# A change to a kernel

A Trainium2 kernel in raw Bass. Each change is traced through the code before it is run; then its result is given, and at the end why.

## The inputs

From the reference program:

~~~python
kernel_name = 'mk_gnn_ffn_d4_gnn_r32_9fc779'
~~~

The reference program's inputs, by name, type and shape:

~~~text
x: float32 [3125, 256]
src: int32 [50000]
dst: int32 [50000]
L0_gnn_W: float32 [4, 64, 256]
L0_gnn_attn: float32 [4, 128]
L0_ffn_gate_w: float32 [256, 8]
L0_ffn_gate_b: float32 [8]
L0_ffn_w1: float32 [8, 256, 1024]
L0_ffn_b1: float32 [8, 1024]
L0_ffn_w2: float32 [8, 1024, 256]
L0_ffn_b2: float32 [8, 256]
L1_gnn_W1: float32 [256, 256]
L1_gnn_b1: float32 [256]
L1_gnn_W2: float32 [256, 256]
L1_gnn_b2: float32 [256]
L1_gnn_wa1: float32 [256]
L1_gnn_ba1: float32 [1]
L1_gnn_wa2: float32 [256]
L1_gnn_ba2: float32 [1]
L1_ffn_Wg: float32 [8, 256]
L1_ffn_bg: float32 [8]
L1_ffn_W1: float32 [8, 1024, 256]
L1_ffn_b1: float32 [8, 1024]
L1_ffn_W2: float32 [8, 256, 1024]
L1_ffn_b2: float32 [8, 256]
L2_gnn_W: float32 [256, 256]
L2_gnn_b: float32 [256]
L2_ffn_gamma: float32 [256]
L2_ffn_beta: float32 [256]
L2_ffn_Wr: float32 [256, 8]
L2_ffn_br: float32 [8]
L2_ffn_W1: float32 [8, 256, 512]
L2_ffn_b1: float32 [8, 512]
L2_ffn_W2: float32 [8, 512, 256]
L2_ffn_b2: float32 [8, 256]
L3_gnn_w1: float32 [256, 256]
L3_gnn_b1: float32 [256]
L3_gnn_gamma: float32 [256]
L3_gnn_beta: float32 [256]
L3_gnn_w2: float32 [256, 256]
L3_gnn_b2: float32 [256]
L3_gnn_w_gcn: float32 [256, 256]
L3_gnn_b_gcn: float32 [256]
L3_ffn_Wg: float32 [256, 8]
L3_ffn_bg: float32 [8]
L3_ffn_W1: float32 [8, 256, 512]
L3_ffn_b1: float32 [8, 512]
L3_ffn_W2: float32 [8, 512, 256]
L3_ffn_b2: float32 [8, 256]
~~~

## The kernel

This version passes the check below. Parts that the changes do not touch are left out, as marked.

~~~python
from contextlib import ExitStack
import concourse.bass as bass
import concourse.mybir as mybir
ALU = mybir.AluOpType
ACT = mybir.ActivationFunctionType
AX = mybir.AxisListType.X
F32 = mybir.dt.float32
I32 = mybir.dt.int32
N = 3125
P = 128
T = -(-N // P)
NP = T * P
LAST = N - (T - 1) * P
U = 5
G = T // U
D = 256
H = D // 128
EDGES = 50000
HEADS = 4
HD = D // HEADS
EXPERTS = 8
# ... lines 22 to 29 left out
RANGES = [(0, 13, [4, 3, 3, 3]), (13, 12, [3, 3, 3, 3])]
class Phase:
# ... lines 32 to 35 left out
    def sb(self, name, shape, dt=F32):
        return self.ctx.enter_context(self.nc.sbuf_tensor(f"{self.name}_{name}", shape, dt))
    def ps(self, name, shape=(128, 512)):
        return self.ctx.enter_context(self.nc.psum_tensor(f"{self.name}_{name}", list(shape), F32))
    def sem(self, name):
        s = self.nc.alloc_semaphore(f"{self.name}_{name}")
        self.sems.append(s)
        return s
# ... lines 44 to 48 left out
def turns(eng, body, last=G):
    body(0)
    with eng.Fori(1, last - 1) as g:
        body(g)
    body(last - 1)
def ago(g, k, n):
    return (g, k - n) if k >= n else (g - 1, k - n + U)
def bcast(row, parts):
    return bass.AP(tensor=row.tensor, offset=row.offset, ap=[[0, parts]] + [list(x) for x in row.ap])
class Kernel:
    def __init__(self, nc, inp, out):
        self.nc, self.inp, self.out = nc, inp, out
        self.ctx = ExitStack()
        def dram(name, shape):
            return nc.dram_tensor(name, shape, F32, kind="Internal").ap()
        self.adj = dram("adj", [NP, NP])
        self.adjT = dram("adjT", [NP, NP])
        self.xres = dram("xres", [NP + SLOTS, D])
# ... lines 67 to 73 stand in the diff
        self.ident = sb("ident", [128, 128])
        self.norm = sb("norm", [P, T])
        self.norm_self = sb("norm_self", [P, T])
# ... lines 77 to 85 left out
        self.a_src = sb("a_src", [P, HEADS, T])
# ... lines 87 to 93 left out
def tiles_of(x):
    return x.rearrange("(t p) d -> p t d", p=P)
def constants(K):
    nc = K.nc
    with Phase(nc, "const") as ph:
        dumped = ph.sb("dumped", [SLOTS, 2, D])
        made, written = ph.sem("made"), ph.sem("written")
        with nc.Block() as block:
            @block.sync
            def _(e):
                e.dma_start(K.xres[0:N, :].rearrange("n d -> (n d)").rearrange("(a b) -> a b", a=P), K.inp["x"].rearrange("n d -> (n d)").rearrange("(a b) -> a b", a=P)).then_inc(written, 16)
                e.wait_ge(made, 1)
                e.dma_start(K.xres[N:NP, :], dumped[0:NP - N, 0, :]).then_inc(written, 16)
                e.dma_start(K.xres[NP:NP + SLOTS, :], dumped[:, 1, :]).then_inc(written, 16)
                e.wait_ge(written, 48)
            @block.gpsimd
            def _(e):
                approx = dict(allow_small_or_imprecise_dtypes=True)
# ... lines 112 to 117 left out
                e.affine_select(out=K.real[:], in_=K.real[:], compare_op=ALU.is_ge, fill=0.0, base=N - 1,
                                pattern=[[-P, T], [0, EXPERTS]], channel_multiplier=-1)
                e.affine_select(out=K.ident[:], in_=K.ident[:], compare_op=ALU.not_equal, fill=1.0, base=0,
                                pattern=[[-1, 128]], channel_multiplier=1)
                e.affine_select(out=K.upto[:], in_=K.upto[:], compare_op=ALU.is_ge, fill=0.0, base=0,
                                pattern=[[1, P]], channel_multiplier=-1)
# ... lines 124 to 128 left out
class Chain:
    def __init__(self, eng, sem):
        self.eng, self.sem, self.n = eng, sem, 0
    def __call__(self, ins):
        self.n += 1
        ins.then_inc(self.sem, 1)
    def settle(self):
        self.eng.wait_ge(self.sem, self.n)
def node_stats(e, link, x, st, mean, rstd, sq, diff, power, x_in=None):
# ... lines 138 to 151 left out
    link(e.scalar_tensor_tensor(out=rstd[:], in0=sq[:], scalar=0.25, in1=rstd[:], op0=ALU.mult, op1=ALU.add))
# ... lines 153 to 155 left out
    asked, given, n = power
# ... lines 157 to 169 left out
    asked, given, n = power
# ... lines 171 to 175 left out
def project(K, layer, w, M, bias, finish_steps):
    nc = K.nc
    with Phase(nc, f"proj{layer}") as ph:
# ... lines 179 to 193 left out
        x_in, w_in = [ph.sem(f"x_in{g}") for g in range(G)], ph.sem("w_in")
        xn_made, turned, xT_made, y_sum, y_made, step = (ph.sem(n) for n in ("xn_made", "turned", "xT_made", "y_sum", "y_made", "step"))
        finished, row_turned, row_made, stored, tile_done = (ph.sem(n) for n in ("finished", "row_turned", "row_made", "stored", "tile_done"))
        base = {}
        power = (ph.sem("var_ready"), ph.sem("rstd_ready"), 1)
        with nc.Block() as block:
# ... lines 200 to 241 left out
                def body(g):
                    for k in range(U):
                        t, s = g * U + k, SLOT[k]
                        e.wait_ge(xn_made, t + 1)
                        if not (isinstance(t, int) and t < 3):
                            e.wait_ge(xT_made, t - BACK[k] + 1)
                        for h in range(H):
                            ins = e.transpose(xT_ps[s][:, h * P:(h + 1) * P], xn[:, k, h * 128:(h + 1) * 128], K.ident[0:P, 0:P])
                        ins.then_inc(turned, 1)
                        if not (isinstance(t, int) and t < 1):
                            product(*ago(g, k, 1))
# ... lines 253 to 259 left out
            def _(e):
                root_of(e, power, sq, rstd)
                def body(g):
                    for k in range(U):
                        t = g * U + k
                        s = SLOT[k]
                        e.wait_ge(turned, t + 1)
                        if not (isinstance(t, int) and t < 3):
                            e.wait_ge(y_sum, t - BACK[k] + 1)
                        e.copy(xT[:, s, :, :].rearrange("p h n -> p (h n)"), xT_ps[s][:, 0:H * P]).then_inc(xT_made, 1)
                turns(e, body)
            @block.vector
            def _(e):
# ... lines 273 to 300 left out
                added = ph.sem("added") if F.get("add_xn") else None
                def body(g):
                    for k in range(U):
                        normalise(g, k)
                        if not (isinstance(g, int) and g * U + k < 2):
                            collect(*ago(g, k, 2))
# ... lines 307 to 314 left out
                else:
                    F["finish"](e, link, y)
                    link.settle()
                e.sem_inc(finished, 1)
                if F.get("rows"):
                    src, cols = F["rows"]
                    e.wait_ge(row_turned, 1)
                    e.tensor_copy(F["rows_sb"][0:cols, :], row_ps[0][0:cols, 0:P]).then_inc(row_made, 1)
# ... lines 323 to 333 stand in the diff
                                         att[:, i:i + 1, :].broadcast_to([P, T, HD]), ALU.mult))
                link.settle()
# ... lines 336 to 347 stand in the diff
    project(K, 0, K.inp["L0_W"], D, None, steps)
EP = 125
ETILES = EDGES // EP
PAIRS = ETILES // 2
ROWS = 100
SHIFT = N // 2
def edge_ranges(K):
    nc = K.nc
    with Phase(nc, "rng") as ph:
        raw = ph.sb("raw", [ROWS, 2, 4 * EP], I32)
        val = ph.sb("val", [ROWS, 2, 4 * EP])
        low, high = ph.sb("low", [ROWS, 2]), ph.sb("high", [ROWS, 2])
        number = ph.sb("number", [ROWS, 2, 2])
        tile_low = ph.sb("tile_low", [ROWS, T])
        m1, m2 = ph.sb("m1", [ROWS, 2, T]), ph.sb("m2", [ROWS, 2, T])
# ... lines 363 to 372 stand in the diff
            @block.sync
# ... lines 374 to 379 stand in the diff
                e.iota(number[:, 0, :], pattern=[[1, 2]], base=1, channel_multiplier=2, **approx).then_inc(made, 1)
                e.iota(number[:, 1, :], pattern=[[-1, 2]], base=PAIRS, channel_multiplier=-2, **approx).then_inc(made, 1)
                e.iota(tile_low[:], pattern=[[P, T]], base=0, channel_multiplier=0, **approx).then_inc(made, 1)
            @block.tensor
            def _(e):
                e.wait_ge(valued, 2)
                for i in range(2):
# ... lines 387 to 392 stand in the diff
                e.wait_ge(edged, 1)
                for i in range(2):
                    e.transpose(fl[0:1, i * T:(i + 1) * T], edge[:, i:i + 1], K.ident[0:T, 0:T]).then_inc(turned3, 1)
            @block.vector
            def _(e):
                link = Chain(e, step)
                def do(ins):
                    link(ins)
                    link.settle()
                e.wait_ge(loaded, 32)
                for i in range(2):
                    e.tensor_copy(val[:, i, :], raw[:, i, :]).then_inc(valued, 1)
                e.wait_ge(valued, 2)
                e.wait_ge(made, 3)
# ... lines 407 to 412 stand in the diff
                do(e.tensor_tensor(m1[:], m1[:], m2[:], ALU.mult))
                for i in range(2):
                    for m in range(2):
                        do(e.tensor_scalar(m2[:, m, :], m1[:, m, :], number[:, i, m:m + 1], None, ALU.mult))
                    do(e.tensor_tensor(ends[:, i, :], m2[:, 0, :], m2[:, 1, :], ALU.max))
                e.sem_inc(ended, 1)
                for i, into in enumerate((K.src_col, K.dst_col)):
# ... lines 420 to 425 stand in the diff
                e.sem_inc(edged, 1)
                e.wait_ge(turned3, 2)
                end, start, many, run, neg = (flat[:, i, :] for i in range(5))
                do(e.memset(one[:], 1.0))
                do(e.tensor_scalar(end, fl[0:1, 0:T], 1.0, None, ALU.max))
                do(e.tensor_scalar(start, fl[0:1, T:2 * T], -1.0, float(PAIRS), ALU.mult, ALU.add))
# ... lines 432 to 439 left out
def count_edges(K):
# ... lines 441 to 444 left out
    with Phase(nc, "cnt") as ph:
        nodes16 = ph.sb("nodes16", [EP, NP], mybir.dt.float16)
        zero = ph.sb("zero", [EP, 512], BF16)
        hot_src = ph.sb("hot_src", [EP, 4, NP], BF16)
        hot_dst = ph.sb("hot_dst", [EP, 4, P], BF16)
        cnt_sb = ph.sb("counts", [P, 3, NP])
        strip = ph.sb("strip", [P, 2, T, P])
        a_row = ph.sb("a_row", [P, HEADS, NP])
        gone = ph.sb("gone", [P, NP])
        junk = ph.sb("junk", [P, 2, NP])
        far = ph.sb("far", [P, 1])
        top = ph.sb("top", [P, HEADS, T])
# ... lines 457 to 472 stand in the diff
        SL2, BK2 = [0, 1, 0, 1, 0], [1, 2, 2, 2, 2]
        def range_of(e, j):
            both = e.value_load(K.range_i[0:1, 0, bass.ds(j, 1)], min_val=0, max_val=256 * PAIRS + PAIRS - 1)
            earlier = e.value_load(K.range_i[0:1, 1, bass.ds(j, 1)], min_val=0, max_val=PAIRS * T)
            return both & 255, both >> 8, earlier
        def pairs_of(e, of_tile, body):
            start, many, earlier = of_tile
            with e.Fori(0, many) as q:
                body((start + q).with_bounds(min_val=0, max_val=PAIRS - 1), earlier + q)
        with nc.Block() as block:
            @block.gpsimd
            def _(e):
                e.iota(nodes16[:], pattern=[[1, NP]], base=-SHIFT, channel_multiplier=0, allow_small_or_imprecise_dtypes=True).then_inc(numbered, 1)
            @block.sync
            def _(e):
                for h in range(HEADS):
                    e.dma_start(a_row[:, h, :], bcast(K.rows_a[h], P)).then_inc(a_in, 16)
                def keep_strip(g, k):
                    j = g * U + k
                    e.wait_ge(stripped, NB * (j + 1))
                    e.sem_inc(seen, 1)
                    e.dma_start(adj3[:, :, bass.ds(j * P, P)], strip[:, SL2[k], :, :]).then_inc(laid[k], 16)
                def body(g):
                    for k in range(U):
                        j = g * U + k
                        e.wait_ge(copied, NB * (j + 1))
                        e.sem_inc(seen, 1)
                        e.dma_start(K.adjT[bass.ds(j * P, P), :], cnt_sb[:, SLOT[k], :]).then_inc(kept[k], 16)
                        if not (isinstance(j, int) and j == 0):
# ... lines 502 to 511 stand in the diff
            @block.tensor
            def _(e):
                e.sem_inc(used, 4)
                e.wait_ge(zeroed, 1)
# ... lines 516 to 526 left out
                def body(g):
# ... lines 528 to 531 left out
                    for k in range(U):
# ... lines 533 to 538 left out
                        def pair(i, c):
                            for s in range(2):
                                e.wait_ge(hot, 2 * c + s + 1)
                                at = bass.ds(2 * (c % 2) + s, 1)
                                for b in range(NB):
                                    n = widths[b] * P
                                    ins = e.matmul(ps[b][0:P, 0:n], hot_dst[:, at, :].rearrange("p a d -> p (a d)"),
                                                   hot_src[:, at, 4 * b * P:4 * b * P + n].rearrange("p a d -> p (a d)"), start=False, stop=False, skip_group_check=True)
                                ins.then_inc(used, 1)
                        pairs_of(e, ahead[k], pair)
                        e.matmul(ps[0][0:P, 0:P], zero[:, 0:P], zero[:, 0:P], start=False, stop=True, skip_group_check=True).then_inc(counted, 1)
                        if not (isinstance(j, int) and j == 0):
                            turn_back(*ago(g, k, 1), fetch)
                        else:
                            fetch()
# ... lines 554 to 561 stand in the diff
                e.wait_ge(zeroed, 2)
                def strip_free(g, k):
                    kb, gb = (k - BK2[k]) % U, g if k - BK2[k] >= 0 else g - 1
                    if not (isinstance(g, int) and g == 0 and k < 2):
                        e.wait_ge(laid[kb], 16 * gb + 16)
                def copy_strip(g, k, b):
                    e.wait_ge(turned, NB * (g * U + k) + b + 1)
                    e.copy(strip[:, SL2[k], 4 * b:4 * b + widths[b], :].rearrange("p t d -> p (t d)"), back[0:P, 0:widths[b] * P]).then_inc(stripped, 1)
                def body(g):
                    for k in range(U):
                        j = g * U + k
                        kb, gb = (k - BACK[k]) % U, g if k - BACK[k] >= 0 else g - 1
                        if not (isinstance(j, int) and j < 3):
                            e.wait_ge(top_made, HEADS * (j - BACK[k] + 1))
                            e.wait_ge(turned, NB * (j - BACK[k] + 1))
                            e.wait_ge(kept[kb], 16 * gb + 16)
                        first = isinstance(j, int) and j == 0
# ... lines 579 to 581 left out
                        for b in range(NB):
                            e.activation(cnt_sb[:, SLOT[k], 4 * b * P:4 * b * P + widths[b] * P], ps[b][0:P, 0:widths[b] * P],
                                         ACT.Copy, accum_out=degp[:, bass.ds(j, 1), b]).then_inc(copied, 1)
# ... lines 585 to 597 left out
            def _(e):
# ... lines 599 to 618 left out
                def body(g):
# ... lines 620 to 623 left out
                    for k in range(U):
                        j = g * U + k
                        def pair(i, c):
                            for s in range(2):
                                e.wait_ge(used, 2 * c + s + 1)
                                at, into = bass.ds(2 * i + s, 1), bass.ds(2 * (c % 2) + s, 1)
                                e.tensor_scalar(hot_dst[:, into, :].rearrange("p a d -> p (a d)"), nodes16[:, bass.ds(j * P, P)], K.dst_col[:, at], None, ALU.is_equal)
                                e.tensor_scalar(hot_src[:, into, :].rearrange("p a d -> p (a d)"), nodes16[:], K.src_col[:, at], None, ALU.is_equal).then_inc(hot, 1)
# ... lines 632 to 648 left out
                link.settle()
                link(e.tensor_tensor(bm[:, 0, :, :], K.b_dst[:], m[:], ALU.subtract))
                link(e.scalar_tensor_tensor(out=bm[:, 1, :, :], in0=K.b_dst[:], scalar=0.01, in1=m[:], op0=ALU.mult, op1=ALU.subtract))
                link.settle()
                e.sem_inc(ready, 1)
                link(e.tensor_scalar(K.norm[:], K.deg[:], 1.0, None, ALU.max))
                link(e.tensor_scalar(K.norm_self[:], K.deg[:], 1.0, None, ALU.add))
# ... lines 656 to 665 stand in the diff
                link.settle()
def aggregate(K, layer, passes, matrix, M, feat_cols, weigh=None, scale=None):
    nc = K.nc
    F32R = mybir.dt.float32r
    attention, sigmoid = weigh == "attention", weigh == "sigmoid"
    WMAX = 13 * P
    with Phase(nc, f"agg{layer}") as ph:
        block_sb = ph.sb("block", [P, U, WMAX])
        feat = ph.sb("feat", [P, U, 2 * M])
        if not weigh:
# ... lines 676 to 678 left out
            split, counts_made = ph.sem("split"), ph.sem("counts_made")
        if weigh:
            wgt = ph.sb("wgt", [P, 3, 2 if attention else 1, WMAX])
        if attention:
            low = ph.sb("low", [P, 3, 2, WMAX])
            rows = ph.sb("rows", [P, 2, 2, 2, WMAX])
# ... lines 685 to 687 left out
        if sigmoid:
            rows = ph.sb("rows", [P, 2, 1, WMAX])
# ... lines 690 to 692 left out
        ps = [ph.ps(f"p{i}") for i in range(8)]
        block_in = [ph.sem(f"block_in{k}") for k in range(U)]
        rows_in = [ph.sem(f"rows_in{i}") for i in range(2)]
        x_in, stored = ph.sem("x_in"), ph.sem("stored")
        half_used = ph.sem("half_used")
        used, copied, tiled, x_made, rows_used = (ph.sem(n) for n in ("used", "copied", "tiled", "x_made", "rows_used"))
        exp_made, max_made, w_made, step = (ph.sem(n) for n in ("exp_made", "max_made", "w_made", "step"))
# ... lines 700 to 702 left out
        def geometry(q):
            first, count, chunks = RANGES[passes[q][0]]
# ... lines 705 to 708 left out
        def x_rows(q):
            first, count, _ = geometry(q)
            v = tiles_of(K.xres[0:NP, :])[:, first:first + count, :]
            return v[:, :, passes[q][1] * xw:(passes[q][1] + 1) * xw] if attention else v
        with nc.Block() as block:
# ... lines 714 to 734 left out
                    def body(g):
                        for k in range(U):
                            t = g * U + k
                            i = q * T + t
                            if not (isinstance(i, int) and i < U):
                                e.wait_ge(used, i - U + 1)
                            e.dma_start(block_sb[:, k, 0:sum(chunks)], matrix[bass.ds(t * P, P), first * P:first * P + sum(chunks)]).then_inc(block_in[k], 16)
                            e.dma_start(feat[:, k, :], K.feat[bass.ds(t * P, P), fc:fc + 2 * M]).then_inc(block_in[k], 16)
# ... lines 743 to 816 left out
                def body(g):
                    for k in range(U):
                        block_of(q * T + g * U + k, g, k)
                        if q > 0 and k == 0 and isinstance(g, int) and g == 0:
                            evacuate(q - 1)
# ... lines 822 to 867 left out
            def _(e):
# ... lines 869 to 903 left out
                for q in range(len(passes)):
                    n = geometry(q)[1] * P
                    def weigh_block(i, g, k):
                        s = SLOT[k]
                        if attention:
                            for a in range(2):
                                e.wait_ge(exp_made, 2 * (NW * i + a) + 2)
                                e.tensor_tensor(wgt[:, s, a, 0:n], wgt[:, s, a, 0:n], low[:, s, a, 0:n], ALU.max).then_inc(max_made, 1)
# ... lines 912 to 916 left out
                        else:
                            e.wait_ge(block_in[k], 32 * (q * G + g) + 32)
                            e.wait_ge(exp_made, i + 1)
                            e.tensor_tensor(wgt[:, s, 0, 0:n], wgt[:, s, 0, 0:n], block_sb[:, k, 0:n], ALU.mult).then_inc(w_made, 1)
                    def split_features(i, g, k):
                        s = SLOT[k]
                        e.wait_ge(block_in[k], 32 * (q * G + g) + 32)
                        if not (isinstance(i, int) and i < 3):
                            e.wait_ge(used, i - BACK[k] + 1)
                        e.tensor_scalar(top12[:, s, :].bitcast(I32), feat[:, k, :].bitcast(I32), -4096, None, ALU.bitwise_and).then_inc(split, 1)
                        e.wait_ge(split, 3 * i + 1)
# ... lines 928 to 943 stand in the diff
        sums = ph.sb("sums", [P, 2, U])
        leaky, dotted, passed = ph.sem("leaky"), ph.sem("dotted"), ph.sem("passed")
# ... lines 946 to 948 left out
        rows = ph.sb("rows", [T, P])
        def tile(e, t, k, o, y, done):
            e.scalar_tensor_tensor(out=o, in0=o, scalar=0.2, in1=o, op0=ALU.mult, op1=ALU.max).then_inc(leaky, 1)
            e.wait_ge(leaky, t + 1)
            e.sem_inc(passed, 1)
# ... lines 954 to 956 left out
            for i, into in enumerate((a1, K.a2)):
                e.tensor_scalar(into[:, bass.ds(t, 1)], sums[:, i, k:k + 1], ba[:, i:i + 1], None, ALU.add).then_inc(done, 1)
            e.tensor_copy(y[:, bass.ds(t, 1), :].rearrange("p a d -> p (a d)"), o[:, D:2 * D]).then_inc(done, 1)
        return dict(
# ... lines 961 to 963 left out
            stores=lambda x, y: [(tiles_of(K.feat)[:, :, 0:D], y), (tiles_of(K.xres[0:NP, :]), x)],
            rows=(a1[:], T), rows_sb=rows,
# ... lines 966 to 972 left out
        return dict(tile=tile, tile_steps=1, stores=lambda x, y: [(tiles_of(K.feat)[:, :, 0:D], y)])
# ... lines 974 to 994 left out
        x_in = [ph.sem(f"x_in{g}") for g in range(G)]
        w_in, stored = ph.sem("w_in"), ph.sem("stored")
        asked, given, step = ph.sem("asked"), ph.sem("given"), ph.sem("step")
        xn_made, turned, xT_made, summed, h1_made, affine, relu_made, h2_made, y_made, finished = (
            ph.sem(n) for n in ("xn_made", "turned", "xT_made", "summed", "h1_made", "affine", "relu_made", "h2_made", "y_made", "finished"))
# ... lines 1000 to 1002 left out
            def _(e):
                load_x(e, K, x, x_in)
                e.dma_start(w[:], K.inp["L3_W"]).then_inc(w_in, 16)
                e.dma_start(par[:], K.inp["L3_par"]).then_inc(w_in, 16)
                e.dma_start(bg[:], bcast(K.inp["L3_gnn_b_gcn"], P)).then_inc(w_in, 16)
                for g in range(G):
                    of = slice(g * U, (g + 1) * U)
                    e.wait_ge(finished, U * (g + 1))
                    e.dma_start(tiles_of(K.feat)[:, of, 0:D], y[:, of, :]).then_inc(stored, 16)
                    e.dma_start(tiles_of(K.xres[0:NP, :])[:, of, :], x[:, of, :]).then_inc(stored, 16)
                e.wait_ge(stored, 32 * G)
# ... lines 1014 to 1050 left out
                def copy(g):
                    for k in range(U):
                        t = g * U + k
                        e.wait_ge(turned, t + 1)
                        e.copy(xT[:, :, bass.ds(t * P, P)], xT_ps[SLOT[k]][:, 0:H * P].rearrange("p (h n) -> p h n", h=H)).then_inc(xT_made, 1)
# ... lines 1056 to 1128 left out
    first = layer == 0
# ... lines 1130 to 1158 left out
        lg_ps, in_tile, tile_sum, table = (ph.ps(n) for n in ("lg_ps", "in_tile", "tile_sum", "table"))
        x_in = [ph.sem(f"x_in{g}") for g in range(G)]
        w_in, stored, asked, given, step = (ph.sem(n) for n in ("w_in", "stored", "asked", "given", "step"))
        xn_made, turned, xT_made, scored, exp_asked, exp_made, oh_made, ranked, hot_made, tabled = (
            ph.sem(n) for n in ("xn_made", "turned", "xT_made", "scored", "exp_asked", "exp_made", "oh_made", "ranked", "hot_made", "tabled"))
# ... lines 1164 to 1167 left out
            def _(e):
                load_x(e, K, x, x_in)
                e.dma_start(gw[:], K.inp[f"L{layer}_gate"]).then_inc(w_in, 16)
                e.dma_start(gb[:], bcast(K.inp[{0: "L0_ffn_gate_b", 1: "L1_ffn_bg", 2: "L2_ffn_br", 3: "L3_ffn_bg"}[layer]], P)).then_inc(w_in, 16)
                if pre:
                    e.dma_start(gain[:, 0, :], bcast(K.inp["L2_ffn_gamma"], P)).then_inc(w_in, 16)
                    e.dma_start(gain[:, 1, :], bcast(K.inp["L2_ffn_beta"], P)).then_inc(w_in, 16)
                w_load(e)
                e.wait_ge(xn_made, T)
                e.dma_start(tiles_of(K.xn), x[:]).then_inc(stored, 16)
                e.wait_ge(stored, 16)
            def score(e, t):
                e.wait_ge(xT_made, t + 1)
                for h in range(H):
                    ins = e.matmul(lg_ps[0:P, t * E:(t + 1) * E], xT[:, t % 3, h, :], gw[:, h, :], start=h == 0, stop=h == H - 1)
                ins.then_inc(scored, 1)
# ... lines 1184 to 1223 left out
                def do(ins):
                    link(ins)
                    link.settle()
# ... lines 1227 to 1343 left out
def experts(K, layer, choices, F, func):
# ... lines 1345 to 1350 left out
    first = layer == 0
    inp = K.inp
    with Phase(nc, f"ffn{layer}") as outer:
# ... lines 1354 to 1365 left out
        with Phase(nc, f"blk{layer}") as ph:
# ... lines 1367 to 1382 left out
            passed = ph.sem("passed")
            h_sum, h_biased, h_act, h_turned, hT_copied, y_sum, y_biased, y_made, guard = (
                ph.sem(n) for n in ("h_sum", "h_biased", "h_act", "h_turned", "hT_copied", "y_sum", "y_biased", "y_made", "guard"))
            def late(v, n=1):
                return not isinstance(v, int) or v >= n
# ... lines 1388 to 1392 left out
            with nc.Block() as block:
                @block.sync
                def _(e):
                    e.dma_start(b1[:].rearrange("p e f -> p (e f)"), bcast(inp[bnames + "1"].rearrange("e f -> (e f)"), 128)).then_inc(b1_in, 16)
# ... lines 1397 to 1505 left out
                def _(e):
# ... lines 1507 to 1519 left out
                    def body(g):
                        of = experts_of(e, g)
                        for s in range(B4):
# ... lines 1523 to 1548 left out
                            e.sem_inc(passed, 1)
                            for i in range(3):
                                ins = e.copy_predicated(y[:, s, :], bad[:, i, :], fill[:, i, :])
                                if i < 2:
                                    ins.then_inc(guard, 1)
                                    e.wait_ge(guard, gd + 5 + i)
                                    e.sem_inc(passed, 1)
                                else:
                                    ins.then_inc(y_made, 1)
                            e.sem_inc(guard, 1)
                    loop(e, body)
def finish(K):
    nc = K.nc
    with Phase(nc, "out") as ph:
        written = ph.sem("written")
        with nc.Block() as block:
            @block.sync
            def _(e):
# ... lines 1567 to 1573 stand in the diff
    project_norm, gather_norm,
    lambda K: experts(K, 2, 2, 512, ACT.Gelu),
    project_mlp, gather_gcn,
# ... lines 1577 to 1579 left out
    K = Kernel(nc, inp, out)
# ... lines 1581 to 1620 left out
~~~

## The check

Each version is built for the chip and then run in the instruction-level simulator with its race detector on. The run must end, and the outputs must be finite and agree with the reference within bounds. A version can fail by a data race, a semaphore race, a deadlock, NaN or inf, wrong values, a read of memory that it has not written, or a refusal by the build. The simulator fills memory that was never written with NaN and refuses most reads of bytes that still belong to an earlier tile.

## Change 1, to the kernel above

~~~diff
--- before.py
+++ after.py
@@ -67,7 +67,7 @@
         self.xn = dram("xn", [NP, D])
         self.feat = dram("feat", [NP, HEADS * (HD + 1)])
         self.rows_a = dram("rows_a", [HEADS, NP])
-        self.rows_bm = dram("rows_bm", [2 * HEADS, NP])
+        self.dst_row = nc.dram_tensor("dst_row", [100, 500], mybir.dt.float16, kind="Internal").ap()
         self.row_a1 = dram("row_a1", [1, NP])
         def sb(name, shape, dt=F32):
             return self.ctx.enter_context(nc.sbuf_tensor(name, shape, dt))
@@ -323,11 +323,10 @@
 def project_attention(K):
     def steps(K, ph):
         tmp = ph.sb("tmp", [P, T, D])
-        feat = ph.sb("feat", [P, T, HEADS, HD + 1])
+        feat = ph.sb("feat", [P, T, HEADS * (HD + 1)])
         att = ph.sb("att", [P, 2, HD])
         rows = ph.sb("rows", [HEADS * T, P])
         def finish(e, link, y):
-            link(e.memset(feat[:, :, :, HD:HD + 1], 1.0))
             for i, into in enumerate((K.a_src, K.b_dst)):
                 for h in range(HEADS):
                     link(e.tensor_tensor(tmp[:, :, h * HD:(h + 1) * HD], y[:, :, h * HD:(h + 1) * HD],
@@ -336,12 +335,12 @@
                 for h in range(HEADS):
                     link(e.tensor_reduce(into[:, h, :], tmp[:, :, h * HD:(h + 1) * HD], AX, ALU.add))
                 link.settle()
-            for h in range(HEADS):
-                link(e.tensor_copy(feat[:, :, h, 0:HD], y[:, :, h * HD:(h + 1) * HD]))
+            link(e.tensor_copy(feat[:, :, 0:D], y[:]))
+            link(e.tensor_copy(feat[:, :, D:D + HEADS].rearrange("p t h -> p h t"), K.a_src[:]))
         return dict(
             loads=[(att[:], bcast(K.inp["L0_gnn_attn"][0:1, :].rearrange("a (i d) -> (a i) d", i=2), P))],
             finish=finish,
-            stores=lambda x, y: [(tiles_of(K.feat), feat[:].rearrange("p t h d -> p t (h d)"))],
+            stores=lambda x, y: [(tiles_of(K.feat), feat[:])],
             rows=(K.a_src[:].rearrange("p h t -> p (h t)"), HEADS * T), rows_sb=rows,
             row_stores=[(K.rows_a.rearrange("h (t p) -> (h t) p", p=P), rows[:])],
         )
@@ -363,10 +362,17 @@
         ends = ph.sb("ends", [ROWS, 2, T])
         edge = ph.sb("edge", [T, 2])
         flat = ph.sb("flat", [1, 5, T])
+        val16 = ph.sb("val16", [ROWS, 4 * EP], mybir.dt.float16)
+        win = ph.sb("win", [ROWS, 2])
+        win_n = ph.sb("win_n", [ROWS, 2], I32)
+        line = ph.sb("line", [1, 4, ROWS])
+        one_w = ph.sb("one_w", [1, ROWS])
         one = ph.sb("one", [1, T])
         tp = [ph.ps(f"tp{i}") for i in range(2)]
         er = [ph.ps(f"er{i}") for i in range(2)]
         fl = ph.ps("fl")
+        wl = ph.ps("wl")
+        rowed, row_stored, windowed, turned4 = (ph.sem(n) for n in ("rowed", "row_stored", "windowed", "turned4"))
         loaded, made, valued, turned, step, ended, turned2, edged, turned3 = (
             ph.sem(n) for n in ("loaded", "made", "valued", "turned", "step", "ended", "turned2", "edged", "turned3"))
         with nc.Block() as block:
@@ -374,6 +380,9 @@
             def _(e):
                 for i, n in enumerate(("src", "dst")):
                     e.dma_start(raw[:, i, :], K.inp[n].rearrange("(a x) -> a x", a=ROWS)).then_inc(loaded, 16)
+                e.wait_ge(rowed, 1)
+                e.dma_start(K.dst_row, val16[:]).then_inc(row_stored, 16)
+                e.wait_ge(row_stored, 16)
             @block.gpsimd
             def _(e):
                 approx = dict(allow_small_or_imprecise_dtypes=True)
@@ -387,6 +396,9 @@
                     for b in range(4):
                         ins = e.transpose(tp[i][0:EP, b * ROWS:(b + 1) * ROWS], val[:, i, b * EP:(b + 1) * EP], K.ident[0:ROWS, 0:ROWS])
                     ins.then_inc(turned, 1)
+                e.wait_ge(windowed, 1)
+                for i in range(2):
+                    e.transpose(wl[0:1, i * ROWS:(i + 1) * ROWS], win[:, i:i + 1], K.ident[0:ROWS, 0:ROWS]).then_inc(turned4, 1)
                 e.wait_ge(ended, 1)
                 for i in range(2):
                     e.transpose(er[i][0:T, 0:ROWS], ends[:, i, :], K.ident[0:ROWS, 0:ROWS]).then_inc(turned2, 1)
@@ -407,6 +419,13 @@
                 pairs = val[:, 1, :].rearrange("a (m x) -> a m x", m=2)
                 do(e.tensor_reduce(low[:], pairs, AX, ALU.min))
                 do(e.tensor_reduce(high[:], pairs, AX, ALU.max))
+                e.tensor_scalar(val16[:], val[:, 1, :], -float(SHIFT), None, ALU.add).then_inc(rowed, 1)
+                do(e.tensor_reduce(win[:, 0:1], low[:], AX, ALU.min))
+                do(e.tensor_reduce(win[:, 1:2], high[:], AX, ALU.max))
+                do(e.tensor_copy(win_n[:], win[:]))
+                do(e.tensor_scalar(win_n[:], win_n[:], 7, None, ALU.arith_shift_right))
+                do(e.tensor_copy(win[:], win_n[:]))
+                e.sem_inc(windowed, 1)
                 for m in range(2):
                     do(e.tensor_scalar(m1[:, m, :], tile_low[:], float(P), low[:, m:m + 1], ALU.add, ALU.is_gt))
                     do(e.tensor_scalar(m2[:, m, :], tile_low[:], high[:, m:m + 1], None, ALU.is_le))
@@ -420,6 +439,17 @@
                     e.wait_ge(turned, i + 1)
                     link(e.tensor_scalar(into[:].rearrange("p (a b) -> p b a", b=4), tp[i][0:EP, 0:4 * ROWS].rearrange("p (b a) -> p b a", b=4),
                                          -float(SHIFT), None, ALU.add))
+                link(e.tensor_scalar(K.src_i[:].rearrange("p (a b) -> p b a", b=4), tp[0][0:EP, 0:4 * ROWS].rearrange("p (b a) -> p b a", b=4), 0.0, None, ALU.add))
+                e.wait_ge(turned4, 2)
+                first_w, many_w, before_w, word_w = (line[:, i, :] for i in range(4))
+                do(e.memset(one_w[:], 1.0))
+                do(e.tensor_copy(first_w, wl[0:1, 0:ROWS]))
+                do(e.scalar_tensor_tensor(out=many_w, in0=wl[0:1, ROWS:2 * ROWS], scalar=1.0, in1=first_w, op0=ALU.add, op1=ALU.subtract))
+                do(e.tensor_tensor_scan(before_w, one_w[:], many_w, 0.0, ALU.mult, ALU.add))
+                do(e.tensor_tensor(before_w, before_w, many_w, ALU.subtract))
+                do(e.scalar_tensor_tensor(out=word_w, in0=many_w, scalar=32.0, in1=first_w, op0=ALU.mult, op1=ALU.add))
+                do(e.scalar_tensor_tensor(out=word_w, in0=before_w, scalar=1024.0, in1=word_w, op0=ALU.mult, op1=ALU.add))
+                do(e.tensor_copy(K.win_i[:], word_w))
                 e.wait_ge(turned2, 2)
                 for i in range(2):
                     do(e.tensor_reduce(edge[:, i:i + 1], er[i][0:T, 0:ROWS], AX, ALU.max))
@@ -457,16 +487,15 @@
         top_j = ph.sb("top_j", [P, U, HEADS])
         degp = ph.sb("degp", [P, T, NB])
         m, t1, t2 = (ph.sb(n, [P, HEADS, T]) for n in ("m", "t1", "t2"))
-        bm = ph.sb("bm", [P, 2, HEADS, T])
-        rows = ph.sb("rows", [HEADS * T, 2, P])
+        bm = K.bm
         root, tmp = ph.sb("root", [P, T]), ph.sb("tmp", [P, T])
         deg_top, top_all = ph.sb("deg_top", [P, 1]), ph.sb("top_all", [1, 1])
         ps = [ph.ps(f"p{i}") for i in range(NB)]
         back = ph.ps("back")
         a_in, hot, used, counted, copied, turned, stripped, gone_made, top_made, top_put = (
             ph.sem(n) for n in ("a_in", "hot", "used", "counted", "copied", "turned", "stripped", "gone_made", "top_made", "top_put"))
-        numbered, seen, passed, step, ready, zeroed, row_turned, row_made, stored, asked, given = (
-            ph.sem(n) for n in ("numbered", "seen", "passed", "step", "ready", "zeroed", "row_turned", "row_made", "stored", "asked", "given"))
+        numbered, seen, passed, step, ready, zeroed, row_turned, asked, given = (
+            ph.sem(n) for n in ("numbered", "seen", "passed", "step", "ready", "zeroed", "row_turned", "asked", "given"))
         kept = [ph.sem(f"kept{k}") for k in range(U)]
         laid = [ph.sem(f"laid{k}") for k in range(U)]
         adj3 = K.adj.rearrange("(t p) d -> p t d", p=P)
@@ -502,10 +531,6 @@
                             keep_strip(*ago(g, k, 1))
                 turns(e, body)
                 keep_strip(G - 1, U - 1)
-                e.wait_ge(row_made, 2)
-                for i in range(2):
-                    e.dma_start(K.rows_bm[i * HEADS:(i + 1) * HEADS, :].rearrange("h (t p) -> (h t) p", p=P), rows[:, i, :]).then_inc(stored, 16)
-                e.wait_ge(stored, 32)
                 for k in range(U):
                     e.wait_ge(kept[k], 16 * G)
                     e.wait_ge(laid[k], 16 * G)
@@ -554,8 +579,6 @@
                 turns(e, body)
                 turn_back(G - 1, U - 1, lambda: None)
                 e.wait_ge(ready, 1)
-                for i in range(2):
-                    e.transpose(ps[i][0:HEADS * T, 0:P], bm[:, i, :, :].rearrange("p h t -> p (h t)"), K.ident[0:P, 0:P]).then_inc(row_turned, 1)
                 e.transpose(ps[2][0:1, 0:P], deg_top[:], K.ident[0:P, 0:P]).then_inc(row_turned, 1)
             @block.scalar
             def _(e):
@@ -656,10 +679,7 @@
                 link.settle()
                 inverse_root(e, link, K.norm, root, tmp, (asked, given, 1))
                 inverse_root(e, link, K.norm_self, root, tmp, (asked, given, 2))
-                for i in range(2):
-                    e.wait_ge(row_turned, i + 1)
-                    e.tensor_copy(rows[:, i, :], ps[i][0:HEADS * T, 0:P]).then_inc(row_made, 1)
-                e.wait_ge(row_turned, 3)
+                e.wait_ge(row_turned, 1)
                 link(e.tensor_reduce(top_all[:], ps[2][0:1, 0:P], AX, ALU.max))
                 link.settle()
                 link(e.tensor_scalar(K.exact[:], top_all[:], EXACT, None, ALU.is_le))
@@ -928,16 +948,225 @@
                         e.tensor_copy(upper[:, s, :], top12[:, s, :]).then_inc(split, 1)
                         e.tensor_tensor(lower[:, s, :], feat[:, k, :], top12[:, s, :], ALU.subtract).then_inc(split, 1)
                     turns_behind(e, q, weigh_block if weigh else split_features, evacuate)
-def read_edges(K):
+CH = 4
+NCH = ETILES // CH
+EC = CH * EP
+FW = HEADS * (HD + 1)
+WORD = (32, 1024)
+def edge_attention(K):
+    nc = K.nc
+    BF16, FP16 = mybir.dt.bfloat16, mybir.dt.float16
+    GROUPS = NCH // 4
+    V = 2 * HEADS
+    with Phase(nc, "att") as ph:
+        x = ph.sb("x", [P, T, D])
+        acc = ph.sb("acc", [P, T, FW])
+        rden = ph.sb("rden", [P, T, HEADS])
+        nodes = ph.sb("nodes", [EP, NP], FP16)
+        mine = ph.sb("mine", [P, T])
+        left = ph.sb("left", [P, T, V])
+        table = ph.sb("table", [P, T, V, 3], BF16)
+        zero = ph.sb("zero", [P, P], BF16)
+        rows = ph.sb("rows", [P, 4, EC], FP16)
+        got = ph.sb("got", [EP, 4, CH, FW])
+        msg = ph.sb("msg", [EP, 4, CH, FW])
+        hotT = ph.sb("hotT", [P, 2, EC], BF16)
+        hot = ph.sb("hot", [EP, 4, CH, P])
+        bme = ph.sb("bme", [EP, 2, CH * V])
+        sa, sb_, sm = (ph.sb(n, [EP, 4, CH, HEADS]) for n in ("sa", "sb", "sm"))
+        lk = [ph.ps(f"lk{i}") for i in range(2)]
+        ag = [ph.ps(f"ag{k}") for k in range(4)]
+        scratch = ph.ps("scratch")
+        numbered, tabled, zeroed, x_in, stored, tick = (ph.sem(n) for n in ("numbered", "tabled", "zeroed", "x_in", "stored", "tick"))
+        row_in = [ph.sem(f"row_in{k}") for k in range(4)]
+        gathered = [ph.sem(f"gathered{k}") for k in range(4)]
+        hotT_made, hotT_used, looked, summed, scored, exp_made, msg_made = (
+            ph.sem(n) for n in ("hotT_made", "hotT_used", "looked", "summed", "scored", "exp_made", "msg_made"))
+        hot_made, agged, chunk_done, evicted, all_in, step, x_made = (
+            ph.sem(n) for n in ("hot_made", "agged", "chunk_done", "evicted", "all_in", "step", "x_made"))
+        PIECES = [(0, 7), (7, 13), (13, 19), (19, 25)]
+        def late(v, n=1):
+            return not isinstance(v, int) or v >= n
+        def window_words(e, g):
+            known = {}
+            def word(k):
+                if k not in known:
+                    v = e.value_load(K.win_i[0:1, bass.ds(4 * g + k, 1)], min_val=0, max_val=1024 * (NCH * T + 1))
+                    known[k] = ((v & 31).with_bounds(min_val=0, max_val=T - 1), ((v >> 5) & 31).with_bounds(min_val=1, max_val=T), v >> 10)
+                return known[k]
+            return word
+        def windows(e, of_chunk, body):
+            first, many, earlier = of_chunk
+            with e.Fori(0, many) as q:
+                body((first + q).with_bounds(min_val=0, max_val=T - 1), earlier + q, (q + 31) >> 5)
+        def chunks(e, body):
+            turns(e, body, GROUPS)
+        with nc.Block() as block:
+            @block.sync
+            def _(e):
+                e.dma_start(x[:], tiles_of(K.xres[0:NP, :])).then_inc(x_in, 16)
+                def body(g):
+                    for k in range(4):
+                        c = 4 * g + k
+                        if late(c, 4):
+                            e.wait_ge(looked, c - 3)
+                            e.sem_inc(tick, 1)
+                        e.dma_start(rows[:, k, :], bcast(K.dst_row[bass.ds(c, 1), :].rearrange("a n -> (a n)"), P)).then_inc(row_in[k], 16)
+                chunks(e, body)
+                for i, (a, b) in enumerate(PIECES):
+                    e.wait_ge(x_made, i + 1)
+                    e.dma_start(tiles_of(K.xres[0:NP, :])[:, a:b, :], x[:, a:b, :]).then_inc(stored, 16)
+                e.wait_ge(stored, 16 * len(PIECES))
+            @block.gpsimd
+            def _(e):
+                approx = dict(allow_small_or_imprecise_dtypes=True)
+                e.iota(mine[:], pattern=[[P, T]], base=-SHIFT, channel_multiplier=1, **approx).then_inc(numbered, 1)
+                e.iota(nodes[:], pattern=[[1, NP]], base=-SHIFT, channel_multiplier=0, **approx).then_inc(numbered, 1)
+                for c in range(NCH):
+                    k = c % 4
+                    if c >= 4:
+                        e.wait_ge(msg_made, c - 3)
+                        e.sem_inc(tick, 1)
+                    for i in range(CH):
+                        t = c * CH + i
+                        e.indirect_dma_start(got[:, k, i, :], None, K.feat, bass.IndirectOffsetOnAxis(ap=K.src_i[:, t:t + 1], axis=0)).then_inc(gathered[k], 16)
+            @block.tensor
+            def _(e):
+                e.sem_inc(hotT_used, 2)
+                def look_up(c, k, of_chunk):
+                    if late(c, 2):
+                        e.wait_ge(summed, c - 1)
+                    e.matmul(lk[k % 2][0:EP, 0:CH * V * 3], zero[:, 0:EP], zero[:, 0:CH * V * 3], start=True, stop=True)
+                    def pair(w, p, again):
+                        e.wait_ge(hotT_made, p + 1)
+                        for i in range(CH):
+                            ins = e.matmul(lk[k % 2][0:EP, i * V * 3:(i + 1) * V * 3], hotT[:, bass.ds(p % 2, 1), i * EP:(i + 1) * EP].rearrange("p a n -> p (a n)"),
+                                           table[:, bass.ds(w, 1), :, :].rearrange("p a v s -> p (a v s)"), start=False, stop=False, skip_group_check=True)
+                        ins.then_inc(hotT_used, 1)
+                    windows(e, of_chunk, pair)
+                    e.matmul(lk[k % 2][0:EP, 0:2], zero[:, 0:EP], zero[:, 0:2], start=False, stop=True, skip_group_check=True).then_inc(looked, 1)
+                def gather_sums(c, k, of_chunk):
+                    e.wait_ge(msg_made, c + 1)
+                    def pair(w, p, again):
+                        e.wait_ge(hot_made, p + 1)
+                        e.wait_ge(evicted, p + 1 + 3 * again)
+                        for i in range(CH):
+                            e.matmul(ag[k][:, 0:FW], hot[:, k, i, :], msg[:, k, i, :], start=i == 0, stop=False)
+                        e.wait_ge(evicted, p + 4)
+                        e.matmul(ag[k][:, 0:FW], K.ident[:], acc[:, bass.ds(w, 1), :].rearrange("p a f -> p (a f)"), start=False, stop=True).then_inc(agged, 1)
+                    windows(e, of_chunk, pair)
+                    e.matmul(scratch[:, 0:2], zero[:, 0:P], zero[:, 0:2], start=True, stop=True).then_inc(chunk_done, 1)
+                e.wait_ge(zeroed, 2)
+                e.wait_ge(tabled, 5)
+                first = window_words(e, 0)
+                look_up(0, 0, first(0))
+                look_up(1, 1, first(1))
+                def body(g):
+                    word = window_words(e, g)
+                    for k in range(4):
+                        c = 4 * g + k
+                        if not (isinstance(c, int) and c + 2 >= NCH):
+                            look_up(c + 2, k + 2, word(k + 2))
+                        gather_sums(c, k, word(k))
+                chunks(e, body)
+            @block.scalar
+            def _(e):
+                e.sem_inc(evicted, 4)
+                def exponent(c, k):
+                    e.wait_ge(scored, c + 1)
+                    if late(c, 4):
+                        e.wait_ge(chunk_done, c - 3)
+                    e.activation(msg[:, k, :, D:FW], sm[:, k, :, :], ACT.Exp).then_inc(exp_made, 1)
+                exponent(0, 0)
+                def body(g):
+                    word = window_words(e, g)
+                    for k in range(4):
+                        c = 4 * g + k
+                        if not (isinstance(c, int) and c + 1 >= NCH):
+                            exponent(c + 1, (k + 1) % 4)
+                        of_chunk = word(k)
+                        def pair(w, p, again):
+                            e.wait_ge(agged, p + 1)
+                            e.copy(acc[:, bass.ds(w, 1), :].rearrange("p a f -> p (a f)"), ag[k][:, 0:FW]).then_inc(evicted, 1)
+                        windows(e, of_chunk, pair)
+                        if isinstance(c, int) and c == NCH - 1:
+                            e.wait_ge(evicted, of_chunk[1] + of_chunk[2] + 4)
+                            e.sem_inc(all_in, 1)
+                chunks(e, body)
+            @block.vector
+            def _(e):
+                link = Chain(e, step)
+                e.memset(zero[:], 0.0).then_inc(zeroed, 1)
+                e.memset(acc[:], 0.0).then_inc(zeroed, 1)
+                e.tensor_copy(left[:].rearrange("p t v -> p v t"), K.bm[:].rearrange("p i h t -> p (i h) t")).then_inc(tabled, 1)
+                for s in range(3):
+                    e.wait_ge(tabled, 2 * s + 1)
+                    e.tensor_copy(table[:, :, :, s], left[:]).then_inc(tabled, 1)
+                    if s < 2:
+                        e.wait_ge(tabled, 2 * s + 2)
+                        e.tensor_tensor(left[:], left[:], table[:, :, :, s], ALU.subtract).then_inc(tabled, 1)
+                e.wait_ge(numbered, 2)
+                def compare_rows(c, k, round_, of_chunk):
+                    e.wait_ge(row_in[k % 4], 16 * round_ + 16)
+                    def pair(w, p, again):
+                        e.wait_ge(hotT_used, p + 1)
+                        e.tensor_scalar(hotT[:, bass.ds(p % 2, 1), :].rearrange("p a n -> p (a n)"), rows[:, k % 4, :], mine[:, bass.ds(w, 1)], None, ALU.is_equal).then_inc(hotT_made, 1)
+                    windows(e, of_chunk, pair)
+                def score(c, k, round_):
+                    a = got[:, k, :, D:FW]
+                    b = bme[:, k % 2, :].rearrange("p (c v) -> p c v", v=V)
+                    e.wait_ge(looked, c + 1)
+                    e.tensor_reduce(bme[:, k % 2, :], lk[k % 2][0:EP, 0:CH * V * 3].rearrange("p (v s) -> p v s", s=3), AX, ALU.add).then_inc(summed, 1)
+                    e.wait_ge(gathered[k], 16 * CH * round_ + 16 * CH)
+                    e.wait_ge(summed, c + 1)
+                    e.tensor_tensor(sa[:, k, :, :], a, b[:, :, 0:HEADS], ALU.add).then_inc(step, 1)
+                    e.scalar_tensor_tensor(out=sb_[:, k, :, :], in0=a, scalar=0.01, in1=b[:, :, HEADS:V], op0=ALU.mult, op1=ALU.add).then_inc(step, 1)
+                    e.wait_ge(step, 2 * c + 2)
+                    e.tensor_tensor(sm[:, k, :, :], sa[:, k, :, :], sb_[:, k, :, :], ALU.max).then_inc(scored, 1)
+                first = window_words(e, 0)
+                compare_rows(0, 0, 0, first(0))
+                compare_rows(1, 1, 0, first(1))
+                score(0, 0, 0)
+                def body(g):
+                    word = window_words(e, g)
+                    for k in range(4):
+                        c = 4 * g + k
+                        if not (isinstance(c, int) and c + 2 >= NCH):
+                            compare_rows(c + 2, k + 2, g + (k + 2) // 4, word(k + 2))
+                        if not (isinstance(c, int) and c + 1 >= NCH):
+                            score(c + 1, (k + 1) % 4, g + (k + 1) // 4)
+                        of_chunk = word(k)
+                        own = K.dst_col[:, bass.ds(c * CH, CH)].rearrange("p (c a) -> p c a", a=1).broadcast_to([EP, CH, P])
+                        def pair(w, p, again):
+                            e.wait_ge(evicted, p + 1 + 3 * again)
+                            e.tensor_tensor(hot[:, k, :, :], nodes[:, bass.ds(w * P, P)].rearrange("p (a n) -> p a n", a=1).broadcast_to([EP, CH, P]), own, ALU.is_equal).then_inc(hot_made, 1)
+                        windows(e, of_chunk, pair)
+                        e.wait_ge(exp_made, c + 1)
+                        e.tensor_tensor(msg[:, k, :, 0:D].rearrange("p c (h f) -> p c h f", h=HEADS), got[:, k, :, 0:D].rearrange("p c (h f) -> p c h f", h=HEADS),
+                                        msg[:, k, :, D:FW].rearrange("p c (h a) -> p c h a", a=1).broadcast_to([EP, CH, HEADS, HD]), ALU.mult).then_inc(msg_made, 1)
+                chunks(e, body)
+                e.wait_ge(all_in, 1)
+                link(e.tensor_scalar(rden[:], acc[:, :, D:FW], 1e-9, None, ALU.max))
+                link.settle()
+                link(e.reciprocal(rden[:], rden[:]))
+                link.settle()
+                e.wait_ge(x_in, 16)
+                for a, b in PIECES:
+                    z = acc[:, a:b, 0:D].rearrange("p t (h f) -> p t h f", h=HEADS)
+                    link(e.tensor_tensor(z, z, rden[:, a:b, :].rearrange("p t (h a) -> p t h a", a=1).broadcast_to([P, b - a, HEADS, HD]), ALU.mult))
+                    link.settle()
+                    e.tensor_tensor(x[:, a:b, :], x[:, a:b, :], acc[:, a:b, 0:D], ALU.add).then_inc(x_made, 1)
+def attend(K):
     with Phase(K.nc, "edges") as ph:
         K.src_col, K.dst_col = ph.sb("src_col", [EP, ETILES]), ph.sb("dst_col", [EP, ETILES])
+        K.src_i = ph.sb("src_i", [EP, ETILES], I32)
         K.range_i = ph.sb("range_i", [1, 2, T], I32)
+        K.win_i = ph.sb("win_i", [1, NCH], I32)
+        K.bm = ph.sb("bm", [P, 2, HEADS, T])
         edge_ranges(K)
         project_attention(K)
         count_edges(K)
-def attend(K):
-    passes = [(r, hp) for hp in range(2) for r in range(2)]
-    aggregate(K, 0, passes, K.adj, HD + 1, lambda p: p[1] * 2 * (HD + 1), "attention")
+        edge_attention(K)
 def project_gate(K):
     def steps(K, ph):
         tmp = ph.sb("tmp", [P, U, 2, D])
@@ -1567,7 +1796,7 @@
                 e.dma_start(K.out.rearrange("n d -> (n d)").rearrange("(a b) -> a b", a=P), K.xres[0:N, :].rearrange("n d -> (n d)").rearrange("(a b) -> a b", a=P)).then_inc(written, 16)
                 e.wait_ge(written, 16)
 STAGES = [
-    constants, read_edges, attend,
+    constants, attend,
     lambda K: experts(K, 0, 1, 1024, ACT.Relu),
     project_gate, gate,
     lambda K: experts(K, 1, 2, 1024, ACT.Relu),
~~~

### Trace

1. Hunks in order.
 - `K.rows_bm` goes; `K.dst_row` [100, 500] fp16 in DRAM arrives.
 - `project_attention`: `feat` becomes [P, T, 260], holding y in columns 0..255 and `a_src` in 256..259; the ones column goes.
 - `edge_ranges`: adds `val16`, `win`, `win_n`, `line`, `one_w`, bank `wl`, semaphores `rowed`, `row_stored`, `windowed`, `turned4`, a store of `dst_row`, two transposes, and writes of `K.src_i` and `K.win_i`.
 - `count_edges`: `bm` becomes `K.bm`; the row transposes, copies and stores go; `row_turned` is awaited at 1 instead of 3.
 - New `edge_attention`: seven PSUM tiles, about 20 semaphores, five engine programs.
 - `attend` now holds the edge phase and calls it; STAGES is shortened.

2. `project_attention`. The `a_src` reductions settle before `e.tensor_copy(feat[:, :, D:D + HEADS]...)`, whose two sides are both [P, 4, 25]. The row width is 256 + 4 = 260, which matches `K.feat`. Closed.

3. `edge_ranges`, vector side. `val16` holds dst - 1562, at most 1637 in magnitude, which fp16 holds exactly. Sync waits for `rowed` before the store and for `row_stored` 16 afterwards. `win` is made by settled steps before `windowed`; tensor waits 1. Tensor takes `windowed` before `ended`, and vector raises them in that order. `turned4` reaches 2 from two transposes, so no cycle arises here. PSUM: 2 + 2 + 1 + 1 = 6 banks.

4. The word. `word_w` = first + 32·many + 1024·before. With 100 chunks and at most 25 windows each, before stays under 2500, so the word stays below 2^24 and fp32 is exact. `v & 31`, `(v >> 5) & 31` and `v >> 10` recover the parts. The scan is inclusive, and subtracting `many_w` makes it exclusive. The producer agrees with `window_words`.

5. `count_edges`. Only the `deg_top` transpose increments `row_turned`, so the wait at 1 matches. `K.bm` is filled by linked instructions and read in a later block. The removed `row_made` wait only fed removed stores. New space there is 1600 (`src_i`) + 400 (`win_i`) less 1024 (`rows`), a small growth; `bm` only moves.

6. `edge_attention` table. Increments of `tabled`: the first copy gives 1, then 2, 3, 4, 5, and the third table slice 6. Tensor has only `e.wait_ge(tabled, 5)`. Can it read slice 2 early? Its only reads of `table` sit in `pair` after `e.wait_ge(hotT_made, p + 1)`. That increment belongs to a vector instruction issued after the slice-2 copy. The Trainium skill's TensorE page calls the vector queue strict FIFO, so slice 2 is covered.

7. `hotT` slots. `hotT_used` starts at 2 and is p' + 3 after pair p'. The wait `p + 1` means pair p - 2 is finished, and the slot is `p % 2`. `lk[k % 2]`: chunk c waits `summed` c - 1, meaning chunk c - 2 was read. Row slots: sync waits `looked` c - 3, so chunk c - 4 has been consumed. All three hold.

8. Gather slots. gpsimd waits `msg_made` c - 3, so chunk c - 4 has been multiplied; each chunk adds 4 · 16 = 64 to `gathered[k]`, and `score` waits 64·(round + 1). `exponent` waits `chunk_done` c - 3 before rewriting `msg` slot k, and vector's message write waits on `exp_made`. No overlap remains.

9. The `evicted` counts. Scalar adds 4 at the start, then one per pair, so after pair p' the value is p' + 5. Vector's loop for `hot` has `e.wait_ge(evicted, p + 1 + 3 * again)`, with `again = (q + 31) >> 5`: 0 for q = 0 and 1 for q = 1 to 24. For q = 0 the wait is p + 1, that is, pair p - 4. Every chunk has at least one window, so slot k's former user, chunk c - 4, is past. For q ≥ 1 the wait is p + 4, that is, pair p - 1, the previous window of the same chunk.

10. Can pair p - 1 of the same chunk be evicted while vector stands in that loop? Scalar's copy needs `e.wait_ge(agged, p + 1)` for that pair. Tensor increments `agged` inside `gather_sums`, whose first line is `e.wait_ge(msg_made, c + 1)`. Vector's `msg_made` increment for chunk c is the multiply placed after `windows(e, of_chunk, pair)` returns, behind `e.wait_ge(exp_made, c + 1)`. So vector needs the eviction of window 0 before it issues window 1's `hot`; the eviction needs tensor's sums; those need `msg_made` of this chunk; and that is issued only after window 1.

11. Numbers, for a chunk c = 0 with many = 2. Window 0: p = 0, wait `evicted` ≥ 1, value 4, passes, `hot_made` 1. Window 1: p = 1, wait `evicted` ≥ 5, value 4. Tensor has done look-ups 0 and 1, perhaps 2, and stands at `msg_made` ≥ 1, value 0. Scalar has done `exponent(0, 0)`, possibly `exponent(1, 1)`, and stands at `agged` ≥ 1, value 0. gpsimd stands at `msg_made` ≥ 1 for chunk 4. No engine moves. With many = 1 throughout, only the q = 0 wait runs and all passes.

12. Does some chunk have many ≥ 2? many is (max dst >> 7) - (min dst >> 7) + 1 over 500 consecutive edges. If dst is unsorted, nearly every chunk spans many windows. If it is sorted, 3125 nodes make 25 windows with 24 inner boundaries, and 50000/3125 = 16 edges per node, so a boundary falls about every 2048 edges. That is not a multiple of 500, so a chunk around the fourth or fifth already straddles node 128. Avoiding this would need every boundary to fall on a multiple of 500 edges, which ordinary graph data does not give.

13. Remaining places. Banks: 2 + 4 + 1 = 7. The `att` tiles sum to about 110 KB a partition, well inside the limit. `bcast` of a register-indexed row takes `row.offset`; how the builder treats that is not shown and carries no verdict.

14. Weighing. Steps 2 to 8 close. The cycle of steps 9 to 11 does not depend on timing; it is met at the first chunk touching two windows, before any output is written. The forecast is a hang in `edge_attention`, with vector, tensor and scalar waiting on one another.

Verdict before the run: it deadlocks (chance of passing: 4 in 100).

### Result

The version deadlocked.

~~~text
DeadlockException: Deadlock detected!
simulate(): machine quiescent with 5 timeline(s) still parked — deadlock:
  Core 0: ACT waits for PE, PE waits for DVE, DVE waits for ACT.
  The program has branches, so an instruction said to be still to come may never run.
  Core 0: ACT is stuck at I-9975 (RegisterAlu, just before kernel.py:1090): att_agged (Sem122) is 20 and must be >= 21. PE I-9030 (Matmult, kernel.py:1056) adds 1 on each pass of its loop, and PE is stuck in that loop at I-8993; 7 more instructions would add to it.
  Core 0: PE is stuck at I-8993 (RegisterMove, just after kernel.py:994): att_msg_made (Sem120) is 20 and must be >= 21. DVE I-10945 (TensorTensor, kernel.py:1145) adds 1 on each pass of its loop, and DVE is stuck in that loop at I-10925; 7 more instructions would add to it.
  Core 0: DVE is stuck at I-10925 (RegisterAlu, just before kernel.py:1142): att_evicted (Sem124) is 24 and must be >= 25. ACT I-9973 (TensorCopy, kernel.py:1090) adds 1 on each pass of its loop, and ACT is stuck in that loop at I-9975; 7 more instructions would add to it.
  Core 0: PL is stuck at I-7201 (EventSemaphore, just before kernel.py:1032): att_msg_made (Sem120) is 20 and must be >= 21. DVE I-10945 (TensorTensor, kernel.py:1145) adds 1 on each pass of its loop, and DVE is stuck in that loop at I-10925; 7 more instructions would add to it.
  ... the rest is left out
~~~

## Trying a fix

Step 10 found this cycle. With 20 pairs done, DVE needs `evicted` 25 before window 1 of chunk 20, ACT needs `agged` 21, and PE needs `msg_made` 21. The repair must issue chunk 20's multiply before its `hot` windows, without weakening a slot guard.

~~~diff
--- before.py
+++ after.py
@@ -1141,8 +1141,8 @@
                             e.wait_ge(evicted, p + 1 + 3 * again)
                             e.tensor_tensor(hot[:, k, :, :], nodes[:, bass.ds(w * P, P)].rearrange("p (a n) -> p a n", a=1).broadcast_to([EP, CH, P]), own, ALU.is_equal).then_inc(hot_made, 1)
-                        windows(e, of_chunk, pair)
                         e.wait_ge(exp_made, c + 1)
                         e.tensor_tensor(msg[:, k, :, 0:D].rearrange("p c (h f) -> p c h f", h=HEADS), got[:, k, :, 0:D].rearrange("p c (h f) -> p c h f", h=HEADS),
                                         msg[:, k, :, D:FW].rearrange("p c (h a) -> p c h a", a=1).broadcast_to([EP, CH, HEADS, HD]), ALU.mult).then_inc(msg_made, 1)
+                        windows(e, of_chunk, pair)
                 chunks(e, body)
                 e.wait_ge(all_in, 1)
~~~

Chunk c's exponent needs only its score, issued one turn earlier, and `chunk_done` c - 3, so `msg_made` can rise before any `hot` window. Tensor and scalar can then drain window 0 and release window 1. The `exp_made` wait still guards the `msg` slot, and the `evicted` waits still guard `hot`. No count or space changes. The remaining risk is values or a race past chunk 20, which the deadlock kept from running. Chance of passing: 87 in 100.

The patched version failed with a data race.

~~~text
RaceCondition: Single-core race (core 0)
READ(att_rden) without proper synchronization with prior op WRITE(att_rden) which is DVE instruction #2053, but this READ is only synchronized with DVE instructions through #2052.
Prior Instruction I-11578 : DVE TensorScalarPtr wait:S[att_all_in]>=1 out=[dt.float32@att_rden_set:[[100, 128], [1, 100]]] in=[dt.float32@att_acc_set+256:[[6500, 128], [260, 25], [1, 4]], 0.000000001] op0=AluOpType.max reverse0=False op1=AluOpType.bypass reverse1=False apply_transpose=False is_tensor_scalar_addr=False is_scalar_tensor_tensor=False is_tensor_tensor_scan=False negate_second_output=False  update:S[att_step]++1
Current Instruction I-11580 : DVE Reciprocal wait:S[att_step]>=1 out=[dt.float32@att_rden_set:[[100, 128], [1, 100]]] in=[dt.float32@att_rden_set:[[100, 128], [1, 100]]]  update:S[att_step]++1
~~~

### A second try, on top of the first

The first fault is gone: DVE reaches the tail behind `all_in`, where a second fault shows that the deadlock had hidden. The message gives the write of `rden` as DVE instruction #2053, its reader as synchronised through #2052, and the reader's wait as `att_step` ≥ 1. `score` already adds 2 to `step` per chunk, 200 over NCH = 100. `link = Chain(e, step)` starts with n = 0, so its first `settle` waits for 1, which chunk 0 met long ago. Every later `settle` in the tail, after `reciprocal` and after each piece's multiply, has the same slip. The repair here makes the chain count the earlier increments. Setting `link.n` once, where the tail begins, mends them all and needs no further semaphore.

~~~diff
--- before.py
+++ after.py
@@ -1147,4 +1147,5 @@
                 chunks(e, body)
                 e.wait_ge(all_in, 1)
+                link.n = 2 * NCH
                 link(e.tensor_scalar(rden[:], acc[:, :, D:FW], 1e-9, None, ALU.max))
                 link.settle()
~~~

The chain starts at 200, so the settles wait for 201 to 206: two for `rden`, four for the pieces. All 200 earlier increments come from `score`, once per chunk, and nothing printed in this phase adds others, so these waits are both reachable and exact. `x_made` keeps its own count of four. What remains is a value error in the new attention or a fault in the stages behind it, neither of which has been checked yet. Chance of passing: 86 in 100.

The patched version passed the check.

The patch cures the race: the tail's waits now count `score`'s 200 increments. The run of the first try had already shown that the move ends the ring. The passing run shows no further fault in the simulator; the patched version was not run on a chip. Nothing of the change is undone. Window 0's `hot` can no longer be built ahead of the `exp_made` wait, an overlap the move gives up. The printed code shows no other place to mend.

## Why change 1 failed

The rule of the first fault is in the code: vector may not wait inside an item for progress that needs its own later instruction for that item. All three engines' parts of the ring are new with the change. A chip would hang too: the Trainium skill's page on debugging hangs lists unsatisfiable semaphore waits as a cause.

The second fault has its own rule. A `Chain` counts only the instructions passed to it, so its `settle` is exact only on a semaphore that holds no other increments, or when `n` starts at their number. Queue order does not replace that wait: the Trainium skill's Vector engine page says that an instruction may read stale data that the one before it on the same engine wrote. `edge_attention` shared `step` between `score` and the chain, and this code too is new with the change.

The trace in hindsight. Steps 9 to 11 decided the deadlock. The example in step 11 uses chunk 0 with two windows; the run met the same pattern at chunk 20.

Step 12 is false in its place: "a chunk around the fourth or fifth already straddles node 128". The counts in the first message show that the first 20 chunks had one window each. For sorted edges that step took them as spread evenly over the nodes, though `dst` is not printed; its conclusion, that some chunk has two windows, held. Step 1 also undercounts: "about 20 semaphores" should be 28, since `edge_attention` makes 20 single ones and the two lists `row_in` and `gathered` of four each; nothing rests on that count.

The trace never follows vector's tail behind `all_in`, and step 13, under "Remaining places", passes it over. The race on `rden` was there, and the deadlock kept it out of sight until the first try. The patched version passed, so the values of the new attention hold in the simulator. The many = 1 case of step 11 was not run to the end; "all passes" there can hold for the waits only, since the tail's race does not depend on the number of windows.

To carry over. When a loop's wait depends on another engine's progress within the same item, check that everything that engine needs for that progress is issued before the wait, and run it by hand for an item with two inner trips as well as one. Then follow the code behind the hang too, and check that a counter used there starts from what its semaphore already holds.
